# A change to a kernel

A Trainium2 kernel in raw Bass. Each change is traced through the code before it is run; then its result is given, and at the end why.

## The inputs

The reference program's inputs, by name, type and shape:

~~~text
L0_attn_a_x: float32 [8, 512, 128]
L0_attn_a_Wq: float32 [128, 128]
L0_attn_a_Wk: float32 [128, 32]
L0_attn_a_Wv: float32 [128, 32]
L0_attn_a_Wo: float32 [128, 128]
L0_attn_b_w_qkv: float32 [128, 3072]
L0_attn_b_w_out: float32 [1024, 128]
L0_attn_b_ln_g: float32 [128]
L0_attn_b_ln_b: float32 [128]
L0_attn_b_mem_beta: float32 [1, 16, 1, 1]
L0_ffn_gate_w: float32 [128, 8]
L0_ffn_gate_b: float32 [8]
L0_ffn_w1: float32 [8, 128, 512]
L0_ffn_b1: float32 [8, 512]
L0_ffn_w2: float32 [8, 512, 128]
L0_ffn_b2: float32 [8, 128]
L1_attn_a_W_in: float32 [128, 128]
L1_attn_a_b_in: float32 [128]
L1_attn_a_B_mat: float32 [128, 16]
L1_attn_a_C_mat: float32 [16, 128]
L1_attn_a_W_B: float32 [128, 128]
L1_attn_a_b_B: float32 [128]
L1_attn_a_W_D: float32 [128, 128]
L1_attn_a_b_D: float32 [128]
L1_attn_a_W_out: float32 [128, 128]
L1_attn_a_b_out: float32 [128]
L1_attn_a_W_ig: float32 [128, 16]
L1_attn_a_b_ig: float32 [16]
L1_attn_a_W_fg: float32 [128, 16]
L1_attn_a_b_fg: float32 [16]
L1_attn_a_gamma: float32 [128]
L1_attn_a_beta: float32 [128]
L1_attn_b_time_decay: float32 [128]
L1_attn_b_time_first: float32 [128]
L1_attn_b_time_mix_k: float32 [1, 1, 128]
L1_attn_b_time_mix_v: float32 [1, 1, 128]
L1_attn_b_time_mix_r: float32 [1, 1, 128]
L1_attn_b_W_key: float32 [128, 128]
L1_attn_b_W_value: float32 [128, 128]
L1_attn_b_W_receptance: float32 [128, 128]
L1_attn_b_W_output: float32 [128, 128]
L1_ffn_w_gate: int32 [384, 128]
L1_ffn_w_up: int32 [384, 128]
L1_ffn_w_down: int32 [128, 384]
~~~

## The kernel

This version passes the check below. Parts that the changes do not touch are left out, as marked.

~~~python
from contextlib import ExitStack
import math
import numpy as np
import concourse.bass as bass
from concourse import mybir
P = 128
B, T = 8, 512
N = B * T
F32, BF16 = mybir.dt.float32, mybir.dt.bfloat16
I32 = mybir.dt.int32
ALU, ACT, AX = mybir.AluOpType, mybir.ActivationFunctionType, mybir.AxisListType
HID = 384
HC = HID // P
FREE = 2
ONE = 1
def start_counters(nc, counters):
    with nc.Block() as block:
        @block.sync
        def _(sp):
            for counter in counters:
                sp.sem_inc(counter, ONE)
def batch(b):
    return bass.ds(b * T, T) if not isinstance(b, int) else slice(b * T, b * T + T)
# ... lines 24 to 81 left out
def tail_layer(nc, s, ctx, done, tag):
    counters = []
    def sem(name):
        counters.append(nc.alloc_semaphore(name=f"{tag}_{name}"))
        return counters[-1]
# ... lines 87 to 93 left out
    consts, folded, fold_kept, zeroed = sem("consts"), sem("folded"), sem("fold_kept"), sem("zeroed")
# ... lines 95 to 99 left out
    delta_ready, mixed, keys_ready, values_ready, recept_ready, v_kept, r_kept = (
# ... lines 101 to 103 left out
    parts, num_ready, den_part, den_ready, den_log, inv_ready, wkv_ready, wkv_out = (
        sem("parts"), sem("num_ready"), sem("den_part"), sem("den_ready"), sem("den_log"), sem("inv_ready"),
        sem("wkv_ready"), sem("wkv_out"))
    at = [0]
    def f32(n):
        a = at[0]
        at[0] += n
        return s.work[:, a:a + n]
    S = 16
# ... lines 113 to 115 left out
    xn = {SSM: f32(T), FFN1: f32(T), RWKV: xn_row[:, 1:T + 1], FFN2: f32(T)}
# ... lines 117 to 129 left out
    E = f32(4 * T).rearrange("p (n t) -> p n t", n=4)
# ... lines 131 to 133 left out
    turn = {SSM: 0, FFN1: 1, RWKV: 2, FFN2: 4}
# ... lines 135 to 167 left out
    bank_of = lambda *use: s.bank(slot[use] % 8)
# ... lines 169 to 188 left out
    if s.last:
        @block.sync
        def _(sp):
# ... lines 192 to 196 left out
    def _(pe):
# ... lines 198 to 202 left out
        def fold():
# ... lines 204 to 209 left out
            last = take("fold", 2)
# ... lines 211 to 300 left out
    def _(pool):
# ... lines 302 to 320 left out
    def _(act):
        def square(layer, b):
            act.wait_ge(centered[layer], ONE + b + 1)
            act.wait_ge(normed[layer], ONE + b)
            act.activation(r[layer], bank_of("center", layer, b), ACT.Square).then_inc(squared[layer], 1)
        def roots(layer, b):
            act.wait_ge(var_ready[layer], ONE + b + 1)
            act.activation(r[layer], bank_of("variance", layer, b), ACT.Ln, bias=s.eps[:, 0:1]).then_inc(logged[layer], 1)
            act.wait_ge(logged[layer], ONE + b + 1)
            act.activation(r[layer], r[layer], ACT.Exp, scale=-0.5).then_inc(rstd_ready[layer], 1)
        def keep_gates(b):
# ... lines 332 to 334 left out
            act.activation(ig, bank[0:S, :], ACT.Tanh, bias=half_b[0], scale=0.5).then_inc(gates_kept, 1)
            act.activation(fg, bank[32:32 + S, :], ACT.Tanh, bias=half_b[1], scale=0.5).then_inc(gates_kept, 1)
            act.activation(bx, bank[64:64 + S, :], ACT.Identity, bias=half_b[2], scale=0.5).then_inc(bx_kept, 1)
        def silu(layer, b):
            for c in range(HC):
                act.wait_ge(gate_ready[layer], ONE + HC * b + c + 1)
                act.wait_ge(h_ready[layer], ONE + HC * max(0, b - 1) + (c + 1 if b else 0))
                act.activation(sg[layer][:, c, :], bank_of("gate", layer, b, c), ACT.Silu).then_inc(silued[layer], 1)
        def keep_values(b):
            act.wait_ge(values_ready, ONE + b + 1)
            act.wait_ge(parts, ONE + 3 * b)
            act.activation(v, bank_of("values", b), ACT.Copy).then_inc(v_kept, 1)
        def keep_recept(b):
            act.wait_ge(recept_ready, ONE + b + 1)
            act.wait_ge(num_ready, ONE + b)
            act.activation(rec, bank_of("recept", b), ACT.Tanh, scale=0.5).then_inc(r_kept, 1)
        def tanh(b):
            act.wait_ge(pre_ready, ONE + b + 1)
            act.wait_ge(post_ready, ONE + b)
            act.activation(th, bank_of("pre", b), ACT.Tanh, bias=b_Df).then_inc(tanhed, 1)
# ... lines 355 to 358 left out
        def square2(b):
            act.wait_ge(post_ready, ONE + b + 1)
            act.wait_ge(scaled, ONE + b)
            act.activation(r2, bank_of("post", b), ACT.Square, bias=b_yc).then_inc(squared2, 1)
        def roots2(b):
            act.wait_ge(var2_ready, ONE + b + 1)
            act.activation(r2, bank_of("variance2", b), ACT.Ln, bias=s.eps[:, 0:1]).then_inc(logged2, 1)
# ... lines 366 to 407 left out
    def _(dve):
        def fold():
            dve.memset(gates_w, 0.0).then_inc(zeroed, 1)
            dve.memset(bx_w, 0.0).then_inc(zeroed, 1)
            dve.memset(hs, 0.0).then_inc(zeroed, 1)
# ... lines 413 to 416 left out
            dve.memset(negw_row, 0.0).then_inc(zeroed, 1)
            dve.wait_ge(zeroed, ONE + 4)
# ... lines 419 to 422 left out
            dve.tensor_scalar(negw_row, negw_row, w_pos, None, ALU.subtract).then_inc(zeroed, 1)
            dve.tensor_scalar(neg_w, w_pos, -1.0, None, ALU.mult).then_inc(zeroed, 1)
            dve.wait_ge(folded, ONE + 1)
            dve.tensor_copy(gates_w[:, 64:64 + S], bank_of("fold", 0)[:, 0:S]).then_inc(fold_kept, 1)
            dve.wait_ge(folded, ONE + 2)
            dve.tensor_copy(folds, bank_of("fold", 1)[:, 0:3 * P]).then_inc(fold_kept, 1)
            dve.wait_ge(folded, ONE + 3)
            last = bank_of("fold", 2)
            dve.tensor_copy(gates_f, last[:, 0:P]).then_inc(fold_kept, 1)
            dve.tensor_tensor(b_Df, last[:, P + 1:P + 2], s.b_D, ALU.add).then_inc(fold_kept, 1)
            dve.tensor_copy(b_yc, last[:, P + 2:P + 3]).then_inc(fold_kept, 1)
            dve.scalar_tensor_tensor(gates_b, last[:, P:P + 1], 0.0, s.b_gates, ALU.add, ALU.add).then_inc(fold_kept, 1)
            dve.wait_ge(fold_kept, ONE + 6)
            for n in range(3):
                last = dve.tensor_scalar(half_b[n], gates_b[32 * n:32 * n + S, :], 0.5, None, ALU.mult)
            last.then_inc(fold_kept, 1)
        def product(layer, b):
# ... lines 440 to 446 left out
            dve.tensor_tensor(xn[layer], bank_of("center", layer, b), r[layer], ALU.mult).then_inc(normed[layer], 1)
        def difference(b):
            dve.wait_ge(normed[RWKV], ONE + b + 1)
            dve.wait_ge(zeroed, ONE + 6)
            dve.tensor_tensor(delta, xn[RWKV], before_x, ALU.subtract).then_inc(delta_ready, 1)
# ... lines 452 to 465 left out
        def hidden(layer, b):
            for c in range(HC):
# ... lines 468 to 471 left out
                dve.tensor_tensor(h[layer][:, c, :], bank_of("up", layer, b, c), sg[layer][:, c, :], ALU.mult).then_inc(h_ready[layer], 1)
        def exponents_of(b):
# ... lines 474 to 480 left out
            dve.tensor_tensor(E[:, 0, :], k, now, ALU.subtract).then_inc(exponents, 1)
            dve.scalar_tensor_tensor(E[:, 1, :], before, neg_w, now, ALU.add, ALU.subtract).then_inc(exponents, 1)
            dve.wait_ge(peak_ready, ONE + b + 1)
            dve.scalar_tensor_tensor(E[:, 2, :], k, s.time_first, peak, ALU.add, ALU.subtract).then_inc(exponents, 1)
        def sums(b):
# ... lines 486 to 488 left out
            dve.wait_ge(v_kept, ONE + b + 1)
# ... lines 490 to 493 left out
        def numerator(b):
# ... lines 495 to 497 left out
            dve.tensor_tensor(peak, past, A[:, 0:T], ALU.mult).then_inc(parts, 1)
            dve.tensor_tensor(kv, own, v, ALU.mult).then_inc(parts, 1)
            dve.wait_ge(parts, ONE + 3 * b + 2)
            dve.tensor_tensor(peak, peak, kv, ALU.add).then_inc(parts, 1)
            dve.wait_ge(r_kept, ONE + b + 1)
            dve.wait_ge(parts, ONE + 3 * b + 3)
# ... lines 504 to 508 left out
        def add_wkv(b):
            dve.wait_ge(wkv_out, ONE + b + 1)
            dve.tensor_tensor(s.x[:, batch(b)], s.x[:, batch(b)], bank_of("wkv_out", b), ALU.add).then_inc(added[RWKV], 1)
        def add_down(layer, b):
            dve.wait_ge(down_ready[layer], ONE + b + 1)
            dve.tensor_tensor(s.x[:, batch(b)], s.x[:, batch(b)], bank_of("down", layer, b), ALU.add).then_inc(added[layer], 1)
        def add_ssm(b):
            dve.wait_ge(rstd2_ready, ONE + b + 1)
            dve.scalar_tensor_tensor(t_ssm, bank_of("post", b), b_yc, r2, ALU.add, ALU.mult).then_inc(scaled, 1)
            dve.wait_ge(scaled, ONE + b + 1)
            dve.wait_ge(beta_added, ONE + b + 1)
            dve.scalar_tensor_tensor(s.x[:, batch(b)], t_ssm, s.gamma, s.x[:, batch(b)], ALU.mult, ALU.add).then_inc(added[SSM], 1)
# ... lines 521 to 555 left out
                add_ssm(b[SSM])
            if on[RWKV]:
                quotient(b[RWKV])
            if on[FFN2]:
                add_down(FFN2, b[FFN2])
        dve.wait_ge(added[FFN2], ONE + B)
    return counters
# ... lines 563 to 569 stand in the diff
        counters.append(nc.alloc_semaphore(name=f"{tag}_{name}"))
# ... lines 571 to 578 stand in the diff
    def f32(n):
# ... lines 580 to 622 stand in the diff
        order = []
        for i in range(STEPS):
            for k in range(2):
                if i < MAXIMA:
                    order.append(("max", 2 * i + k))
                if 0 <= i - LAG < MAXIMA:
                    order.append(("exp", 2 * (i - LAG) + k))
        return order
    order = score_uses()
# ... lines 632 to 639 stand in the diff
    def _(sp):
        sp.dma_start(table, s.gqa_tables).then_inc(tables, 16)
        s.load_rest(sp)
        sp.wait_ge(tables, ONE + 16)
# ... lines 644 to 698 stand in the diff
                                   start=True, stop=True)
            elif name == "turn":
                pe.wait_ge(raw_ready, ONE + n + 1)
                for a in range(TILES):
                    mm = pe.transpose(misc[:, a * P:(a + 1) * P], raw[:, a * P:(a + 1) * P], s.ident)
# ... lines 704 to 710 stand in the diff
            mm.then_inc(misc_ready, 1)
# ... lines 712 to 723 stand in the diff
                misc_work(*misc_use(i))
    @block.scalar
# ... lines 726 to 749 stand in the diff
        def keep_raw(Q):
            act.wait_ge(pv_ready, ONE + 4 * Q + 4)
            if Q:
                act.wait_ge(misc_ready, ONE + use["turn", Q - 1] + 1)
            act.activation(raw, pv, ACT.Copy).then_inc(raw_ready, 1)
        def keep_out(b):
            act.wait_ge(misc_ready, ONE + use["back", b] + 1)
            act.activation(oT, misc, ACT.Copy).then_inc(o_kept, 1)
            act.wait_ge(o_kept, ONE + b + 1)
# ... lines 759 to 764 stand in the diff
                    weights(2 * (i - LAG) + k)
            if i % 8 == (LAG + 8) % 8 and 0 <= i - LAG - 8 < MAXIMA:
                keep_raw((i - LAG - 8) // 8)
            if misc_use(i):
                name, n = misc_use(i)
                if name == "keys":
                    keep_keys(n)
                elif name == "queries":
                    keep_queries(n)
                elif name == "back":
                    keep_out(n)
    @block.vector
    def _(dve):
        dve.memset(mrow, 0.0).then_inc(zeroed, 1)
        dve.memset(vaug, 0.0).then_inc(zeroed, 1)
        dve.wait_ge(zeroed, ONE + 2)
# ... lines 781 to 799 stand in the diff
            dve.wait_ge(misc_ready, ONE + use["values", b] + 1)
            if b > 1:
                dve.wait_ge(pv_ready, ONE + 16 * (b - 1))
            dve.tensor_copy(vaug[:, b % 2, :, :, 0:HD],
                            misc[:, 0:TILES * 32].rearrange("p (n g d) -> p n g d", n=TILES, g=KV)).then_inc(v_kept, 1)
            dve.wait_ge(v_kept, ONE + b + 1)
            dve.sem_inc(misc_read, 1)
        def divide(Q):
            turned = misc.rearrange("p (n i c) -> p n i c", n=TILES, i=QUAD)
            q = Q % KV
# ... lines 810 to 818 stand in the diff
        def add_out(b):
            dve.wait_ge(misc_ready, ONE + use["out", b] + 1)
            dve.tensor_tensor(s.x[:, batch(b)], s.x[:, batch(b)], misc, ALU.add).then_inc(x_added, 1)
            dve.wait_ge(x_added, ONE + b + 1)
            dve.sem_inc(misc_read, 1)
        for i in range(STEPS):
# ... lines 825 to 830 stand in the diff
                    shift(n)
                elif name == "values":
                    keep_values(n)
                elif name == "turn":
                    divide(n)
                elif name == "out":
                    add_out(n)
# ... lines 838 to 845 left out
def infini_layer(nc, s, ctx, done, tag):
    counters = []
    def sem(name):
        counters.append(nc.alloc_semaphore(name=f"{tag}_{name}"))
        return counters[-1]
# ... lines 851 to 853 left out
    v_ready, v_kept = sem("v_ready"), sem("v_kept")
    scored, masked, row_max, shifted, sm_exp = (
        sem("scored"), sem("masked"), sem("row_max"), sem("shifted"), sem("sm_exp"))
    row_sum, row_inv, weight, weighed, turned = (
        sem("row_sum"), sem("row_inv"), sem("weight"), sem("weighed"), sem("turned"))
# ... lines 859 to 866 left out
    q_ready, o_kept, ot_ready, ot_kept, out_ready, x_added = (
        sem("q_ready"), sem("o_kept"), sem("ot_ready"), sem("ot_kept"), sem("out_ready"), sem("x_added"))
    at = [0]
    def f32(n):
        a = at[0]
        at[0] += n
        return s.work[:, a:a + n]
# ... lines 874 to 878 left out
    D = f32(2 * 512).rearrange("p (i s n) -> p i s n", i=2, s=2)
# ... lines 880 to 911 left out
    part = lambda g: slice(32 * g, 32 * g + 32)
# ... lines 913 to 955 left out
    def _(sp):
        for u in range(UNITS):
            for c in range(2):
# ... lines 959 to 962 left out
                for i in range(1 + c):
                    sp.wait_ge(d_ready, cnt(u, 4, 2 * c + i + 1))
                    for st in range(2):
                        for g in range(G):
                            sp.dma_start(dch[64 * st + 32 * i:64 * st + 32 * i + 32, 256 * g:256 * g + 256],
                                         D[part(g), i, st, :]).then_inc(moved, 16)
    @block.tensor
    def _(pe):
        norm_pe(pe, s, done)
        norm_pe(pe, s, done + B, again=True)
        pe.wait_ge(affine, ONE + B)
# ... lines 974 to 980 left out
        def take(*use):
            if place[use] >= 2:
                pe.wait_ge(*given_back(turns[place[use] - 2]))
            return turn_bank(*use)
        def values(u, n):
# ... lines 986 to 990 left out
        def scores(u, j, free):
# ... lines 992 to 998 left out
            mm.then_inc(scored, 1)
# ... lines 1000 to 1055 left out
        def inner_queries(u, c):
            pe.wait_ge(turned, cnt(u, 2, 2))
            pe.wait_ge(v_kept, cnt(u, 4, 4))
# ... lines 1059 to 1071 left out
            inner(PQ, u, c, QUERY, False).then_inc(q_ready, 1)
# ... lines 1073 to 1191 left out
    def _(act):
# ... lines 1193 to 1224 left out
        def second_half_placed(u):
            act.wait_ge(d_ready, cnt(u, 4, 2))
            act.wait_ge(state_ready, cntp(u, 7, chunk(u, 0)))
            for st in range(2):
                for g in range(G):
                    last = act.activation(dch[64 * st + 32:64 * st + 64, 256 * g:256 * g + 256], D[part(g), 1, st, :], ACT.Copy)
# ... lines 1231 to 1292 left out
    def _(pool):
        def rope(u, n):
# ... lines 1295 to 1303 left out
            else:
                if p > 1:
                    pool.wait_ge(scored, cnt(u, 2, 1))
                for e in range(2):
                    last = pool.tensor_tensor(kb[half(e), p % 2, :, e, :],
# ... lines 1309 to 1312 left out
        def shift(u, j):
# ... lines 1314 to 1341 left out
    def _(dve):
# ... lines 1343 to 1425 left out
        def turn(u, j):
# ... lines 1427 to 1450 left out
        def states_added(u, c):
# ... lines 1452 to 1454 left out
            for e in range(2):
                old = state[half(e), :, :, 64 * e:64 * e + 64]
                change = s.psum[half(e), KB:KB + 2, :].rearrange("p s (c n) -> p s c n", c=CH)
                if m:
                    last = dve.tensor_tensor(old, old, change, ALU.add)
                else:
                    last = dve.tensor_copy(old, change)
# ... lines 1462 to 1538 left out
E, MC = 8, 4
# ... lines 1540 to 1545 left out
def moe_layer(nc, s, ctx, done, tag):
    counters = []
    def sem(name):
        counters.append(nc.alloc_semaphore(name=f"{tag}_{name}"))
        return counters[-1]
# ... lines 1551 to 1555 left out
    turned, xt_ready, staged, up_ready = sem("turned"), sem("xt_ready"), sem("staged"), sem("up_ready")
# ... lines 1557 to 1559 left out
    at = [0]
    def f32(n):
        a = at[0]
        at[0] += n
        return s.work[:, a:a + n]
# ... lines 1565 to 1595 left out
    def _(sp):
# ... lines 1597 to 1599 left out
        with sp.Fori(0, TILES_MOE // 2) as pair:
            t = pair * 2
            for u in range(2):
                sp.wait_ge(turned, ONE + t)
# ... lines 1604 to 1606 left out
    def _(pe):
# ... lines 1608 to 1625 left out
        pe.wait_ge(tokens_scaled, ONE + B)
        with pe.Fori(0, TILES_MOE // 2) as pair:
            t = pair * 2
            for u in range(2):
# ... lines 1630 to 1633 left out
                mm.then_inc(turned, 1)
# ... lines 1635 to 1663 left out
    def _(pool):
# ... lines 1665 to 1685 left out
    def _(act):
# ... lines 1687 to 1689 left out
        with act.Fori(0, TILES_MOE // 2) as pair:
            t = pair * 2
            for u in range(2):
                act.wait_ge(down_ready, ONE + t + u)
                act.wait_ge(up_ready, ONE + t * MC + (u * MC + 2))
                for c in range(2):
                    act.activation(h[:, u, c, :], s.bank(2 + 2 * u)[:, c * R:(c + 1) * R], ACT.Relu,
                                   bias=own[:, u, B1 + c:B1 + c + 1]).then_inc(h_act, 1)
            for u in range(2):
                act.wait_ge(down_ready, ONE + t + (u + 2))
                act.wait_ge(back_ready, ONE + t)
                act.activation(yt[:, u, :], s.bank(6 + u)[:, 0:R], ACT.Identity, bias=own[:, u, B2:B2 + 1]).then_inc(yt_ready, 1)
            for u in range(2):
                act.wait_ge(back_ready, ONE + t + (u + 1))
                act.wait_ge(out_free, ONE + t)
                act.activation(tile_out[:, u, :], s.bank(6 + u)[:, R:2 * R], ACT.Copy).then_inc(y_ready, 1)
    @block.vector
    def _(dve):
# ... lines 1708 to 1719 left out
        dve.tensor_reduce(best, score, AX.X, ALU.max).then_inc(step, 1)
        after(2)
        dve.tensor_tensor(t0, score, wide(best), ALU.subtract).then_inc(step, 1)
        dve.wait_ge(exped, ONE + 1)
        after(3)
        dve.tensor_reduce(best, t0, AX.X, ALU.add).then_inc(step, 1)
# ... lines 1726 to 1730 left out
        for is_best, pool in ((first, score), (t1, t0)):
# ... lines 1732 to 1736 left out
            dve.tensor_reduce(best, pool, AX.X, ALU.max).then_inc(step, 1)
# ... lines 1738 to 1742 left out
            dve.tensor_reduce(best, is_best, AX.X, ALU.max).then_inc(step, 1)
# ... lines 1744 to 1753 left out
        dve.tensor_reduce(best, t1, AX.X, ALU.max).then_inc(step, 1)
# ... lines 1755 to 1760 left out
        dve.tensor_reduce(weight, t0, AX.X, ALU.add).then_inc(step, 1)
        after(n + 7)
        for b in range(B):
            if b == 4:
# ... lines 1765 to 1775 left out
                dve.tensor_reduce(tiles, filled.rearrange("p (e m) -> p e m", e=E), AX.X, ALU.add).then_inc(step, 1)
# ... lines 1777 to 1779 left out
                dve.tensor_tensor(first_row, tiles_upto, tiles, ALU.subtract).then_inc(step, 1)
                dve.tensor_tensor(upto, upto, total, ALU.subtract).then_inc(step, 1)
# ... lines 1782 to 1789 left out
                dve.tensor_reduce(row_f, t0, AX.X, ALU.add).then_inc(step, 1)
# ... lines 1791 to 1799 left out
        dve.tensor_reduce(owner_f, past.rearrange("p (t e) -> p t e", e=E), AX.X, ALU.add).then_inc(step, 1)
# ... lines 1801 to 1804 left out
        with dve.Fori(0, TILES_MOE // 2) as pair:
# ... lines 1806 to 1811 left out
            for u in range(2):
                dve.wait_ge(turned, ONE + t + (u + 1))
# ... lines 1814 to 1821 left out
        for b in range(B):
            dve.wait_ge(result_turned, ONE + b + 1)
            dve.tensor_tensor(s.x[:, batch(b)], s.x[:, batch(b)], s.bank(b % 6), ALU.add).then_inc(x_added, 1)
        dve.wait_ge(x_added, ONE + B)
    return counters
def _columns(sizes):
    at, out = 0, {}
    for name, n in sizes:
        out[name] = (at, at + n)
        at += n
    return out, at
WEIGHTS, WEIGHT_COLS = _columns(
    [("avg", P), ("cent", P), ("ident", P)]
    + [("w_qkv", 3 * CH * P), ("w_out", CH * P), ("ln_g", 1), ("ln_b", 1), ("mem_beta", 4)]
    + [("rope_cos", T), ("rope_sin", T), ("causal", SEG)]
    + [("Wv", 32), ("Wo", P)]
    + [(name, P) for name in ("W_inT", "W_BT", "W_D", "W_outT", "C_mat")] + [(name, 16) for name in ("W_ig", "W_fg", "B_mat")]
    + [(name, 1) for name in ("b_in", "b_B", "b_D", "b_out", "b_gates", "gamma", "beta")]
    + [(name, P) for name in ("W_key", "W_value", "W_receptance", "W_output")]
    + [(name, 1) for name in ("time_decay", "time_first", "mix_k", "mix_v", "mix_r")]
    + [("gate_w", E), ("gate_b", E), ("low_first", E), ("high_first", E), ("before", P), ("ramp", TILES_MOE)]
)
# ... lines 1844 to 1850 stand in the diff
            return ctx.enter_context(nc.sbuf_tensor(name, shape, dt))
        def sem(name):
            return ctx.enter_context(nc.semaphore("norm_" + name))
        w = sb("w", [P, WEIGHT_COLS])
        wf = sb("wf", [P, INT_COLS])
        weight = lambda name: w[:, WEIGHTS[name][0]:WEIGHTS[name][1]]
        integer = lambda name: wf[:, INTS[name][0]:INTS[name][1]]
        s = Shared()
        s.avg, s.cent, s.ident = weight("avg"), weight("cent"), weight("ident")
# ... lines 1860 to 1869 left out
        s.low_first, s.high_first, s.before, s.ramp = weight("low_first"), weight("high_first"), weight("before"), weight("ramp")
# ... lines 1871 to 1873 left out
        s.xn = sb("xn", [P, N])
# ... lines 1875 to 1892 left out
        consts = ctx.enter_context(nc.semaphore("consts"))
        s.stored = ctx.enter_context(nc.semaphore("stored"))
        start_counters(nc, norm_counters)
        with nc.Block() as block:
            @block.sync
            def _(sp):
# ... lines 1899 to 1902 left out
            def _(dve):
# ... lines 1904 to 1917 left out
        def dequantise(dve):
            dve.tensor_scalar(wf[:, :], wi, float(np.float32(1.0 / 127.0)), None, ALU.mult).then_inc(consts, 1)
            dve.wait_ge(consts, 2)
        s.load_rest, s.clear_rows, s.rest_there, s.dequantise = load_rest, clear_rows, rest_there, dequantise
        s.out = out
        done = 0
        for n, kind in enumerate(layers):
            s.last = n == len(layers) - 1
            with ExitStack() as own:
                counters = LAYERS[kind](nc, s, own, done, f"l{n}")
            nc.all_engine_barrier()
            nc.clear_and_free_semaphores(counters)
            nc.all_engine_barrier()
            done += 2 * B if kind == "infini" else B
LAYERS = {"tail": tail_layer, "gqa": gqa_layer, "infini": infini_layer,
          "moe": moe_layer}
# ... lines 1934 to 1949 stand in the diff
    angle = (np.arange(T, dtype=np.float32)[:, None] * freqs).astype(np.float32)
    feature = np.arange(P) % ID
    cos = np.cos(angle)[:, feature // 2].T
    sin = np.sin(angle)[:, feature // 2].T * np.where(feature % 2, 1.0, -1.0).astype(np.float32)[:, None]
    row, column = np.arange(P) % SEG, np.arange(SEG)
    causal = np.where(column[None, :] <= row[:, None], np.float32(0), np.float32(-1e30))
    return cos.astype(np.float32), sin.astype(np.float32), causal.astype(np.float32)
def lay_out(i):
    f = lambda name: np.asarray(i[name])
    x = np.ascontiguousarray(f("L0_attn_a_x").reshape(N, P).T)
    avg = np.full((P, P), 1.0 / P, np.float32)
    col = lambda a: np.concatenate([a.reshape(-1, 1), np.zeros((P - a.size, 1), a.dtype)])
    rows = lambda a: np.concatenate([a, np.zeros((P - a.shape[0], a.shape[1]), a.dtype)])
    parts = {"avg": avg, "cent": np.eye(P, dtype=np.float32) - avg, "ident": np.eye(P, dtype=np.float32)}
    parts["w_qkv"] = f("L0_attn_b_w_qkv")
    parts["w_out"] = f("L0_attn_b_w_out").reshape(CH, P, P).transpose(1, 0, 2).reshape(P, CH * P)
    parts["ln_g"], parts["ln_b"] = col(f("L0_attn_b_ln_g")), col(f("L0_attn_b_ln_b"))
    gate = f("L0_attn_b_mem_beta").reshape(2, G, 2).transpose(1, 0, 2).reshape(G, 1, 4)
    parts["mem_beta"] = np.broadcast_to(gate, (G, 32, 4)).reshape(P, 4)
    parts["rope_cos"], parts["rope_sin"], parts["causal"] = infini_constants()
    for name in ("Wv", "Wo"):
        parts[name] = f("L0_attn_a_" + name)
    for name in ("W_D", "W_ig", "W_fg", "B_mat"):
        parts[name] = f("L1_attn_a_" + name)
    for name in ("W_in", "W_B", "W_out"):
        parts[name + "T"] = f("L1_attn_a_" + name).T
    parts["C_mat"] = rows(f("L1_attn_a_C_mat"))
    for name in ("b_in", "b_B", "b_D", "b_out", "gamma", "beta"):
        parts[name] = col(f("L1_attn_a_" + name))
# ... lines 1979 to 1982 left out
        parts[name] = f("L1_attn_b_" + name).T
    for name in ("time_decay", "time_first"):
        parts[name] = col(f("L1_attn_b_" + name))
# ... lines 1986 to 1997 left out
        wd.T.reshape(HC, P, P).transpose(1, 0, 2).reshape(P, HID)], axis=1)
# ... lines 1999 to 2017 left out
~~~

## The check

Each version is built for the chip and then run in the instruction-level simulator with its race detector on. The run must end, and the outputs must be finite and agree with the reference within bounds. A version can fail by a data race, a semaphore race, a deadlock, NaN or inf, wrong values, a read of memory that it has not written, or a refusal by the build. The simulator fills memory that was never written with NaN and refuses most reads of bytes that still belong to an earlier tile. The race detector takes semaphore waits and drains, with what follows from them, as order. Queue order serves between TensorE's matmuls and transposes, except in the row-tile case below; on another engine it does not order a compute instruction's write after an earlier compute instruction's read, whatever the distance. It also counts as data races, when nothing orders them, two engines on one PSUM bank and 32-partition quadrant, reads included; two matmuls from different row tiles of one tiling mode into one bank and quadrant; and two Pool instructions in which different Q7 cores both read or both write the same 16 partitions, the cores being counted from each operand's start partition. A wait on an engine's compute instruction covers its earlier compute instructions. Most reads of SBUF or PSUM bytes last written under another tensor's name are refused, padding included.

## Change 1, to the kernel above

~~~diff
--- before.py
+++ after.py
@@ -563,7 +563,7 @@
 HEADS, KV, HD = 16, 4, 8
 QUAD = HEADS // KV
 TILES = T // P
-SLOPE_ROW, MAX_ROW = 2 * HD, 2 * HD + 1
+SLOPE_ROW, MAX_ROW = 3 * HD, 3 * HD + 3
 def gqa_layer(nc, s, ctx, done, tag):
     counters = []
     def sem(name):
@@ -571,8 +571,10 @@
         return counters[-1]
     tables, zeroed = sem("tables"), sem("zeroed")
     misc_ready, misc_read = sem("misc_ready"), sem("misc_read")
-    k_kept, k_ready, q_kept, q_shifted = sem("k_kept"), sem("k_ready"), sem("q_kept"), sem("q_shifted")
+    k_kept, k_parts, k_ready = sem("k_kept"), sem("k_parts"), sem("k_ready")
+    q_kept, q_parts, q_ready, q_shifted = sem("q_kept"), sem("q_parts"), sem("q_ready"), sem("q_shifted")
     scored, maxed, keyed, exped = sem("scored"), sem("maxed"), sem("keyed"), sem("exped")
+    max_parts = sem("max_parts")
     v_kept, pv_ready, raw_ready = sem("v_kept"), sem("pv_ready"), sem("raw_ready")
     inv_ready, divided, o_kept, x_added = sem("inv_ready"), sem("divided"), sem("o_kept"), sem("x_added")
     at = [0]
@@ -580,43 +582,53 @@
         a = at[0]
         at[0] += n
         return s.work[:, a:a + n]
+    def bf16(n):
+        return f32(n // 2).bitcast(BF16)
     table = f32(GQA_COLS)
     part_of = lambda name: table[:, GQA[name][0]:GQA[name][1]]
     Wq = part_of("Wq").rearrange("p (q n) -> p q n", q=KV)
-    Wk = part_of("Wk").rearrange("p (a n) -> p a n", a=2)
-    slopes, key_rows = part_of("slopes"), part_of("key_rows")
-    qop = f32(3 * T).rearrange("p (a t) -> p a t", a=3)
-    kop = f32(4 * T).rearrange("p (b a t) -> p b a t", b=2, a=2)
+    Wk, slopes, key_rows = part_of("Wk"), part_of("slopes"), part_of("key_rows")
+    q_high, q_mid, k_high, k_mid = (part_of("masks")[:, n:n + 1] for n in range(4))
+    ident_b = bf16(P)
+    q_raw, k_raw = f32(2 * T).rearrange("p (a t) -> p a t", a=2), f32(T)
+    q_rest, k_rest = f32(T), f32(T)
+    q_high_part, q_mid_part, k_high_part, k_mid_part = (bf16(T) for _ in range(4))
+    QBUF = 4
+    qop = bf16(QBUF * 2 * T).rearrange("p (a n t) -> p a n t", a=QBUF, n=2)
+    kop = bf16(2 * 2 * T).rearrange("p (b n t) -> p b n t", b=2, n=2)
     vaug = f32(2 * TILES * KV * 32).rearrange("p (b n g c) -> p b n g c", b=2, n=TILES, g=KV)
-    mrow = f32(2 * T).rearrange("p (a n c) -> p a n c", a=2, n=TILES)
+    mx = f32(2 * 16).rearrange("p (a n i) -> p a n i", a=2, n=TILES)
+    mrest = f32(16).rearrange("p (n i) -> p n i", n=TILES)
+    mrow = bf16(2 * T).rearrange("p (a n i c) -> p a n i c", a=2, n=TILES, i=QUAD)
     E = f32(2 * QUAD * T).rearrange("p (a i t) -> p a i t", a=2, i=QUAD)
     raw = f32(T)
     inv = f32(16).rearrange("p (n i) -> p n i", n=TILES)
-    on = f32(T).rearrange("p (n h d) -> p n h d", n=TILES, h=HEADS)
+    on = f32(2 * T).rearrange("p (b n h d) -> p b n h d", b=2, n=TILES, h=HEADS)
     oT = f32(T)
     assert at[0] <= s.work.shape[1]
     misc, pv = s.bank(7), s.bank(6)
     rows = lambda r: slice(32 * r, 32 * r + 32)
-    QUADS, LAG = B * KV, 11
+    QUADS, LAG = B * KV, 13
     MAXIMA = 8 * QUADS
-    STEPS = 8 * (QUADS - 1) + 25
+    STEPS = 8 * (QUADS - 1) + 29
     placed = {}
     for Q in range(QUADS):
-        placed[8 * Q + 8] = "shift", Q
-        placed[8 * Q + 20] = "turn", Q
-        if Q:
-            placed[8 * Q - 2] = "queries", Q
-        if Q % 2 == 0 and Q:
-            placed[8 * Q - 6] = "keys", Q // 2
+        last = Q == QUADS - 1
+        placed[8 * Q + 10] = "shift", Q
+        placed[8 * Q + 24] = "turn", Q
+        if Q > 1:
+            placed[8 * Q - 10] = "queries", Q
         if Q % KV == 0:
-            placed[8 * Q + 5] = "values", Q // KV
+            placed[8 * Q + 12] = "values", Q // KV
+            if Q:
+                placed[8 * Q - 12] = "keys", Q // KV
         if Q % KV == KV - 1:
-            placed[8 * Q + (26 if Q < QUADS - 1 else 22)] = "back", Q // KV
-            placed[8 * Q + (42 if Q < QUADS - 1 else 24)] = "out", Q // KV
-    assert len(placed) == 2 * QUADS + QUADS - 1 + 2 * B - 1 + 3 * B
+            placed[8 * Q + (26 if last else 36)] = "back", Q // KV
+            placed[8 * Q + (28 if last else 44)] = "out", Q // KV
+    assert len(placed) == 2 * QUADS + QUADS - 2 + B - 1 + 3 * B
     misc_use = placed.get
     use = {}
-    for name in [("keys", 0), ("queries", 0)] + [misc_use(i) for i in range(STEPS)]:
+    for name in [("keys", 0), ("queries", 0), ("queries", 1)] + [misc_use(i) for i in range(STEPS)]:
         if name:
             use[name] = len(use)
     def score_uses():
@@ -632,8 +644,7 @@
     RING = 6
     slot = {name: n for n, name in enumerate(order)}
     bank_of = lambda which, n: s.bank(slot[which, n] % RING)
-    max_head = lambda n: n // 2 % 2 * 2 + n % 2
-    exp_head = max_head
+    head = lambda n: n // 2 % 2 * 2 + n % 2
     start_counters(nc, counters)
     block = ctx.enter_context(nc.Block())
     @block.sync
@@ -644,55 +655,114 @@
     @block.gpsimd
     def _(pool):
         pool.wait_ge(tables, ONE + 16)
+        pool.wait_ge(zeroed, ONE + 4)
+        def key_operands(b):
+            high, mid = k_high_part, k_mid_part
+            pool.wait_ge(k_kept, ONE + b + 1)
+            pool.tensor_tensor(k_raw, k_raw, key_rows, ALU.add).then_inc(k_parts, 1)
+            pool.wait_ge(k_parts, ONE + 4 * b + 1)
+            pool.tensor_scalar(high, k_raw, k_high, None, ALU.mult).then_inc(k_parts, 1)
+            pool.wait_ge(k_parts, ONE + 4 * b + 2)
+            pool.tensor_tensor(k_rest, k_raw, high, ALU.subtract).then_inc(k_parts, 1)
+            pool.wait_ge(k_parts, ONE + 4 * b + 3)
+            if b > 1:
+                pool.wait_ge(keyed, ONE + 64 * (b - 1))
+            pool.tensor_copy(kop[:, b % 2, 0, :], k_rest).then_inc(k_ready, 1)
+            pool.wait_ge(k_ready, ONE + 2 * b + 1)
+            pool.tensor_scalar(mid, kop[:, b % 2, 0, :], k_mid, None, ALU.mult).then_inc(k_parts, 1)
+            pool.wait_ge(k_parts, ONE + 4 * b + 4)
+            pool.tensor_tensor(kop[:, b % 2, 1, :], k_rest, mid, ALU.subtract).then_inc(k_ready, 1)
+        def query_operands(Q):
+            high, mid = q_high_part, q_mid_part
+            pool.wait_ge(q_kept, ONE + Q + 1)
+            pool.tensor_scalar(high, q_raw[:, Q % 2, :], q_high, None, ALU.mult).then_inc(q_parts, 1)
+            pool.wait_ge(q_parts, ONE + 3 * Q + 1)
+            pool.tensor_tensor(q_rest, q_raw[:, Q % 2, :], high, ALU.subtract).then_inc(q_parts, 1)
+            pool.wait_ge(q_parts, ONE + 3 * Q + 2)
+            if Q >= QBUF:
+                pool.wait_ge(keyed, ONE + 16 * (Q - QBUF + 1))
+            pool.tensor_copy(qop[:, Q % QBUF, 0, :], q_rest).then_inc(q_ready, 1)
+            pool.wait_ge(q_ready, ONE + 2 * Q + 1)
+            pool.tensor_scalar(mid, qop[:, Q % QBUF, 0, :], q_mid, None, ALU.mult).then_inc(q_parts, 1)
+            pool.wait_ge(q_parts, ONE + 3 * Q + 3)
+            pool.tensor_tensor(qop[:, Q % QBUF, 1, :], q_rest, mid, ALU.subtract).then_inc(q_ready, 1)
+        def maximum_parts(Q):
+            high, mid, low = (mrow[:, Q % 2, :, :, MAX_ROW + n] for n in range(3))
+            pool.wait_ge(maxed, ONE + 16 * Q + 16)
+            if Q > 1:
+                pool.wait_ge(misc_ready, ONE + use["shift", Q - 2] + 1)
+            pool.tensor_copy(high, mx[:, Q % 2, :, :]).then_inc(max_parts, 1)
+            pool.wait_ge(max_parts, ONE + 4 * Q + 1)
+            pool.tensor_tensor(mrest, mx[:, Q % 2, :, :], high, ALU.subtract).then_inc(max_parts, 1)
+            pool.wait_ge(max_parts, ONE + 4 * Q + 2)
+            pool.tensor_copy(mid, mrest).then_inc(max_parts, 1)
+            pool.wait_ge(max_parts, ONE + 4 * Q + 3)
+            pool.tensor_tensor(low, mrest, mid, ALU.subtract).then_inc(max_parts, 1)
+        key_operands(0)
+        query_operands(0)
+        query_operands(1)
         s.clear_rows(pool)
-        for n in range(2 * B):
-            pool.wait_ge(k_kept, ONE + n + 1)
-            pool.tensor_tensor(kop[:, n // 2 % 2, n % 2, :], kop[:, n // 2 % 2, n % 2, :], key_rows, ALU.add).then_inc(k_ready, 1)
+        for i in range(STEPS):
+            if i % 8 == 0 and 0 < i <= MAXIMA:
+                maximum_parts(i // 8 - 1)
+            if misc_use(i):
+                name, n = misc_use(i)
+                if name == "keys":
+                    key_operands(n)
+                elif name == "queries":
+                    query_operands(n)
     @block.tensor
     def _(pe):
         norm_pe(pe, s, done)
         s.rest_there(pe)
         pe.wait_ge(tables, ONE + 16)
-        pe.wait_ge(zeroed, ONE + 3)
+        pe.wait_ge(zeroed, ONE + 4)
         def bank_free(which, n):
             if slot[which, n] >= RING:
                 user, m = order[slot[which, n] - RING]
                 pe.wait_ge(maxed if user == "max" else exped, ONE + m + 1)
-        def query_scores(n):
-            Q, r, qt = n // 16, max_head(n), n % 16 // 4
+        def query_scores(n, part):
+            Q, r, qt = n // 16, head(n), n % 16 // 4
             if n % 16 == 0:
-                pe.wait_ge(q_kept, ONE + Q + 1)
-                pe.wait_ge(k_ready, ONE + Q // 2 + 1)
-            bank_free("max", n)
-            pe.matmul(bank_of("max", n), qop[rows(r), Q % 3, qt * P:(qt + 1) * P], kop[rows(r), Q // 4 % 2, Q // 2 % 2, :],
-                      start=True, stop=True, tile_position=(32 * r, 0)).then_inc(scored, 1)
-        def key_scores(n):
-            Q, r, kt = n // 16, exp_head(n), n % 16 // 4
+                pe.wait_ge(q_ready, ONE + 2 * Q + part + 1)
+                pe.wait_ge(k_ready, ONE + 2 * (Q // KV) + part + 1)
+            if part == 0:
+                bank_free("max", n)
+            mm = pe.matmul(bank_of("max", n), qop[rows(r), Q % QBUF, part, qt * P:(qt + 1) * P], kop[rows(r), Q // KV % 2, part, :],
+                           start=part == 0, stop=part == 1, tile_position=(32 * r, 0))
+            if part == 1:
+                mm.then_inc(scored, 1)
+        def key_scores(n, part):
+            Q, r, kt = n // 16, head(n), n % 16 // 4
             if n % 16 == 0:
                 pe.wait_ge(q_shifted, ONE + Q + 1)
-            bank_free("exp", n)
-            pe.matmul(bank_of("exp", n), kop[rows(r), Q // 4 % 2, Q // 2 % 2, kt * P:(kt + 1) * P], qop[rows(r), Q % 3, :],
-                      start=True, stop=True, tile_position=(32 * r, 0)).then_inc(keyed, 1)
+            if part == 0:
+                bank_free("exp", n)
+            mm = pe.matmul(bank_of("exp", n), kop[rows(r), Q // KV % 2, part, kt * P:(kt + 1) * P], qop[rows(r), Q % QBUF, part, :],
+                           start=part == 0, stop=part == 1, tile_position=(32 * r, 0))
+            if part == 1:
+                mm.then_inc(keyed, 1)
         def weighed_values(n):
             Q, kt = n // 4, n % 4
             pe.wait_ge(exped, ONE + 4 * n + 4)
             if kt == 0:
                 pe.wait_ge(raw_ready, ONE + Q)
-                pe.wait_ge(v_kept, ONE + Q // 4 + 1)
+                pe.wait_ge(v_kept, ONE + Q // KV + 1)
             for i in range(QUAD):
-                mm = pe.matmul(pv[rows(i), :], vaug[:, Q // 4 % 2, kt, Q % 4, :], E[:, kt % 2, i, :],
+                mm = pe.matmul(pv[rows(i), :], vaug[:, Q // KV % 2, kt, i, :], E[:, kt % 2, i, :],
                                start=kt == 0, stop=kt == TILES - 1)
             mm.then_inc(pv_ready, 1)
         def misc_work(name, n):
             pe.wait_ge(misc_read, ONE + use[name, n])
             if name == "keys":
-                mm = pe.matmul(misc, Wk[:, n % 2, :], s.xn[:, batch(n // 2)], start=True, stop=True)
+                mm = pe.matmul(misc, Wk, s.xn[:, batch(n)], start=True, stop=True)
             elif name == "queries":
-                mm = pe.matmul(misc, Wq[:, n % 4, :], s.xn[:, batch(n // 4)], start=True, stop=True)
+                mm = pe.matmul(misc, Wq[:, n % KV, :], s.xn[:, batch(n // KV)], start=True, stop=True)
             elif name == "shift":
-                pe.wait_ge(maxed, ONE + 16 * n + 16)
+                pe.wait_ge(max_parts, ONE + 4 * n + 4)
                 for a in range(TILES):
-                    mm = pe.transpose(misc[:, a * P:(a + 1) * P], mrow[:, n % 2, a, :], s.ident)
+                    mm = pe.matmul(misc[:, a * P:(a + 1) * P], mrow[:, n % 2, a, :, :].rearrange("p i c -> p (i c)"), ident_b,
+                                   start=True, stop=True)
             elif name == "values":
                 for a in range(TILES):
                     mm = pe.matmul(misc[:, 32 * a:32 * a + 32], s.xn[:, n * T + a * P:n * T + (a + 1) * P], s.Wv,
@@ -704,7 +774,7 @@
             elif name == "back":
                 pe.wait_ge(divided, ONE + 4 * n + 4)
                 for a in range(TILES):
-                    mm = pe.transpose(misc[:, a * P:(a + 1) * P], on[:, a, :, :].rearrange("p h d -> p (h d)"), s.ident)
+                    mm = pe.transpose(misc[:, a * P:(a + 1) * P], on[:, n % 2, a, :, :].rearrange("p h d -> p (h d)"), s.ident)
             else:
                 pe.wait_ge(o_kept, ONE + n + 1)
                 mm = pe.matmul(misc, s.Wo, oT, start=True, stop=True)
@@ -712,12 +782,14 @@
         pe.wait_ge(s.normed, ONE + done + B)
         misc_work("keys", 0)
         misc_work("queries", 0)
+        misc_work("queries", 1)
         for i in range(STEPS):
-            for k in range(2):
-                if i < MAXIMA:
-                    query_scores(2 * i + k)
-                if 0 <= i - LAG < MAXIMA:
-                    key_scores(2 * (i - LAG) + k)
+            for part in range(2):
+                for k in range(2):
+                    if i < MAXIMA:
+                        query_scores(2 * i + k, part)
+                    if 0 <= i - LAG < MAXIMA:
+                        key_scores(2 * (i - LAG) + k, part)
             if (i - LAG) % 2 == 0 and 0 <= i - LAG - 2 < MAXIMA:
                 weighed_values((i - LAG - 2) // 2)
             if misc_use(i):
@@ -726,24 +798,23 @@
     def _(act):
         norm_act(act, s, done)
         act.wait_ge(tables, ONE + 16)
-        def keep_keys(n):
-            b, a = n // 2, n % 2
-            act.wait_ge(misc_ready, ONE + use["keys", n] + 1)
-            if b > 1:
-                act.wait_ge(keyed, ONE + 16 * (4 * (b - 2) + 2 * a + 2))
-            act.activation(kop[:, b % 2, a, :], misc, ACT.Copy).then_inc(k_kept, 1)
-            act.wait_ge(k_kept, ONE + n + 1)
+        def keep_keys(b):
+            act.wait_ge(misc_ready, ONE + use["keys", b] + 1)
+            if b:
+                act.wait_ge(k_parts, ONE + 4 * b - 1)
+            act.activation(k_raw, misc, ACT.Copy).then_inc(k_kept, 1)
+            act.wait_ge(k_kept, ONE + b + 1)
             act.sem_inc(misc_read, 1)
         def keep_queries(Q):
             act.wait_ge(misc_ready, ONE + use["queries", Q] + 1)
-            if Q > 2:
-                act.wait_ge(keyed, ONE + 16 * (Q - 2))
-            act.activation(qop[:, Q % 3, :], misc, ACT.Identity, bias=slopes[:, Q % 4:Q % 4 + 1],
+            if Q > 1:
+                act.wait_ge(q_parts, ONE + 3 * (Q - 2) + 2)
+            act.activation(q_raw[:, Q % 2, :], misc, ACT.Identity, bias=slopes[:, Q % KV:Q % KV + 1],
                            scale=HD ** -0.5).then_inc(q_kept, 1)
             act.wait_ge(q_kept, ONE + Q + 1)
             act.sem_inc(misc_read, 1)
         def weights(n):
-            Q, r, kt = n // 16, exp_head(n), n % 16 // 4
+            Q, r, kt = n // 16, head(n), n % 16 // 4
             act.wait_ge(keyed, ONE + n + 1)
             act.wait_ge(pv_ready, ONE + max(0, 4 * Q + kt - 1))
             act.activation(E[:, kt % 2, r, :], bank_of("exp", n), ACT.Exp).then_inc(exped, 1)
@@ -759,6 +830,7 @@
             act.sem_inc(misc_read, 1)
         keep_keys(0)
         keep_queries(0)
+        keep_queries(1)
         for i in range(STEPS):
             if 0 <= i - LAG < MAXIMA:
                 for k in range(2):
@@ -781,19 +853,18 @@
         dve.memset(vaug[:, :, :, :, HD:HD + 1], 1.0).then_inc(zeroed, 1)
         norm_dve(dve, s, done)
         s.rest_there(dve)
-        s.dequantise(dve)
-        dve.wait_ge(zeroed, ONE + 3)
+        dve.tensor_copy(ident_b, s.ident).then_inc(zeroed, 1)
+        dve.wait_ge(zeroed, ONE + 4)
         def maxima(n):
-            Q, r, qt = n // 16, max_head(n), n % 16 // 4
+            Q, r, qt = n // 16, head(n), n % 16 // 4
             if n % 16 == 0 and Q > 1:
-                dve.wait_ge(misc_ready, ONE + use["shift", Q - 2] + 1)
+                dve.wait_ge(max_parts, ONE + 4 * (Q - 1))
             dve.wait_ge(scored, ONE + n + 1)
-            dve.tensor_reduce(mrow[:, Q % 2, qt, 32 * r + MAX_ROW:32 * r + MAX_ROW + 1], bank_of("max", n), AX.X,
-                              ALU.max).then_inc(maxed, 1)
+            dve.tensor_reduce(mx[:, Q % 2, qt, r:r + 1], bank_of("max", n), AX.X, ALU.max).then_inc(maxed, 1)
         def shift(Q):
             dve.wait_ge(misc_ready, ONE + use["shift", Q] + 1)
             dve.wait_ge(scored, ONE + 16 * Q + 16)
-            dve.tensor_tensor(qop[:, Q % 3, :], qop[:, Q % 3, :], misc, ALU.subtract).then_inc(q_shifted, 1)
+            dve.tensor_tensor(qop[:, Q % QBUF, 1, :], qop[:, Q % QBUF, 1, :], misc, ALU.subtract).then_inc(q_shifted, 1)
             dve.wait_ge(q_shifted, ONE + Q + 1)
             dve.sem_inc(misc_read, 1)
         def keep_values(b):
@@ -810,9 +881,9 @@
             dve.wait_ge(misc_ready, ONE + use["turn", Q] + 1)
             dve.reciprocal(inv, turned[:, :, :, HD]).then_inc(inv_ready, 1)
             dve.wait_ge(inv_ready, ONE + Q + 1)
-            if Q >= KV and q == 0:
-                dve.wait_ge(misc_ready, ONE + use["back", Q // KV - 1] + 1)
-            dve.tensor_tensor(on[:, :, q * QUAD:(q + 1) * QUAD, :], turned[:, :, :, 0:HD],
+            if Q >= 2 * KV and q == 0:
+                dve.wait_ge(misc_ready, ONE + use["back", Q // KV - 2] + 1)
+            dve.tensor_tensor(on[:, Q // KV % 2, :, :, :].rearrange("p n (i q) d -> p n i q d", q=KV)[:, :, :, q, :], turned[:, :, :, 0:HD],
                               inv.unsqueeze(3).to_broadcast([P, TILES, QUAD, HD]), ALU.mult).then_inc(divided, 1)
             dve.wait_ge(divided, ONE + Q + 1)
             dve.sem_inc(misc_read, 1)
@@ -825,6 +896,8 @@
             if i < MAXIMA:
                 for k in range(2):
                     maxima(2 * i + k)
+            if i == 4:
+                s.dequantise(dve)
             if misc_use(i):
                 name, n = misc_use(i)
                 if name == "shift":
@@ -1844,7 +1917,7 @@
 INTS, INT_COLS = _columns([("wgate", HID), ("wup", HID), ("wdown", HID)])
 class Shared:
     pass
-GQA, GQA_COLS = _columns([("Wq", KV * P), ("Wk", 2 * P), ("slopes", KV), ("key_rows", T)])
+GQA, GQA_COLS = _columns([("Wq", KV * P), ("Wk", P), ("slopes", KV), ("masks", 4), ("key_rows", T)])
 def build(nc, x_in, weights, ints, gqa_tables, expert_w, out, layers):
     with ExitStack() as ctx:
         def sb(name, shape, dt=F32):
@@ -1934,16 +2007,25 @@
 def gqa_constants(Wq, Wk):
     start = 2.0 ** (-2.0 ** (-(math.log2(HEADS) - 3)))
     slope = np.array([start * start ** i for i in range(HEADS)], dtype=np.float32)
+    eight_bits = lambda a: (a.view(np.uint32) & np.uint32(0xFFFF0000)).view(np.float32)
+    high = eight_bits(slope)
+    mid = eight_bits(slope - high)
+    slope_parts = (high, mid, slope - high - mid)
     parts = {name: np.zeros((P, b - a), np.float32) for name, (a, b) in GQA.items()}
-    for q in range(KV):
-        for i in range(QUAD):
-            head, at = QUAD * q + i, 32 * i
-            parts["Wq"][:, q * P + at + q % 2 * HD:][:, 0:HD] = Wq[:, head * HD:(head + 1) * HD]
-            parts["Wk"][:, q // 2 * P + at + q % 2 * HD:][:, 0:HD] = Wk[:, q * HD:(q + 1) * HD]
-            parts["slopes"][at + SLOPE_ROW, q] = slope[head]
+    masks = parts["masks"]
     for i in range(QUAD):
-        parts["key_rows"][32 * i + SLOPE_ROW] = np.arange(T)
-        parts["key_rows"][32 * i + MAX_ROW] = 1
+        at = 32 * i
+        for c in range(3):
+            rows = slice(at + c * HD, at + (c + 1) * HD)
+            parts["Wk"][:, rows] = Wk[:, i * HD:(i + 1) * HD]
+            for q in range(KV):
+                parts["Wq"][:, q * P:(q + 1) * P][:, rows] = Wq[:, (QUAD * i + q) * HD:(QUAD * i + q + 1) * HD]
+            masks[rows] = ((0, 0, 1, 1), (0, 1, 0, 1), (1, 1, 0, 0))[c]
+            for q in range(KV):
+                parts["slopes"][at + SLOPE_ROW + c, q] = slope_parts[c][QUAD * i + q]
+            masks[at + SLOPE_ROW + c] = (0, 1, 0, 1)
+            parts["key_rows"][at + SLOPE_ROW + c] = np.arange(T) - T // 2
+            parts["key_rows"][at + MAX_ROW + c] = 1
     return np.concatenate([parts[name] for name in GQA], axis=1)
 def infini_constants():
     freqs = np.float32(10000.0) ** (-np.arange(0, ID, 2, dtype=np.float32) / np.float32(ID))
~~~

### Trace

1. Hunks in order.
- Constants: SLOPE_ROW 24, MAX_ROW 27.
- Semaphores: k_parts, q_parts, q_ready and max_parts are added.
- Buffers: bf16 qop (4 buffers, 2 parts), kop (2 by 2), mrow and ident_b; fp32 q_raw, k_raw, q_rest, k_rest, mx and mrest; `on` doubled.
- Schedule: LAG 13, new `placed`.
- Pool: three splitting helpers run from the step loop, with clear_rows after the prologue.
- PE: two-part scores, shift by bf16 matmul, and vaug indexed by i.
- ACT: keep_keys and keep_queries go to raw buffers.
- DVE: ident_b copy, dequantise at i == 4, maxima into mx, shift on part 1, new head layout in `on`.
- Host: masks, Wk, Wq, slopes, key_rows.

2. Space. Table is 512+128+4+4+512 = 1160. Then ident_b 64, raws 1536, rests 1024, four parts 1024, qop 2048, kop 1024, vaug 1024, mx and mrest 48, mrow 512, E 4096, raw 512, inv 16, on 1024, oT 512. The sum is 15624 columns against 12564 before. The width of `s.work` is on left-out lines, so nothing follows for the assert; it stays a small risk.

3. Is the arithmetic of the split right? In c=0 (masks 0,0,1,1), qop is (qh, qh) and kop is (km, kl). In c=1 (0,1,0,1), qop is (qh, qm) and kop is (kh, km). In c=2 (1,1,0,0), qop is (qm, ql) and kop is (kh, kh). The sum is qh(kh+km+kl) + qm(kh+km) + ql·kh, which is near fp32. Slope rows 24..26 have masks (0,1,0,1): kop part 0 is the position −256..255, exact in 8 significant bits, and part 1 is 0. The query side holds the three slope parts. The −256 offset adds one constant per query, which softmax cancels.

4. Max rows 27..29 have zero masks. k_raw is 1 there, so kop parts are (1, 1); qop parts are (0, 0). The shift subtracts misc from part 1 only, so high+mid+low is subtracted once. Each part is already bf16 and 0 − part is exact. Other mrow columns are 0 from `dve.memset(mrow, 0.0)`, so feature rows stay unchanged.

5. Heads. Row group i holds key head i and query head 4i+q. Values use `kt, i`, and `on` is written at "(i q)" with the same q. Shapes on both sides are [128, 4, 4, 8]. Consistent.

6. Does `placed` collide? Shift is 2 mod 8, turn 0, queries 6. Modulo 32, keys are 20, values 12, back 28 and out 4. Last back is 248+26 = 274 (last shift is 258) and last out is 276, below STEPS 277. The count is 32+32+30+7+24 = 125, and the assert gives 64+30+7+24 = 125.

7. PSUM ring. Each steady step takes four consecutive slots of six banks, so the four open two-part groups sit in four banks. Part 0 has start=True and clears only its own bank; part 1 adds from the same row tile. Both `bank_free` calls come before part 0. The previous user's reader has finished through maxed or exped, which also orders a former row tile. No conflict. Only part 1 increments scored or keyed, so the counts stay 16 per quad.

8. Pool key chain. k_parts goes up four per batch: add, high, rest, mid. For b=1, `keep_keys` waits ONE+3, which is the rest instruction, the last reader of k_raw. The kop reuse at b=2 waits keyed ONE+64, meaning quads 0..3 are scored; their maxima matmuls came earlier on PE. Keys b are placed at 32b−12, while the needed scores end at step 32b−20, so no cycle.

9. Pool query chain. q_parts goes up three per Q. keep_queries(2) waits ONE+2, covering both q_raw[0] readers. Could q_rest be overwritten while the last subtract of Q still reads it? Before its write, Q+1 waits q_parts ONE+3(Q+1)+1, an increment by a later Pool instruction, which covers the subtract. For q_high_part the reader is covered by `ONE + 3 * Q + 2`. For q_mid_part the same later waits serve.

10. qop reuse. Q=4 waits keyed ONE+16, quad 0 done. Those matmuls waited for q_shifted, so the DVE write is ordered too. Queries Q are placed at 8Q−10; the needed keyed matmuls end at 8(Q−4)+20 = 8Q−12. The margin is positive, also at Q=31: 238 against 236.

11. Maxima. maximum_parts(Q) runs at step 8Q+8 after maxed 16Q+16, and shift is at 8Q+10. mx reuse at Q=2 waits max_parts ONE+4, quad 0 finished. mrow reuse waits for the shift of Q−2. mrest is rewritten only after a wait on the new high instruction, covering the old low. Quad 31 has its parts at i=256, allowed by `i <= MAXIMA`.

12. shift writes qop part 1 after scored 16Q+16. PE had waited q_ready 2Q+2 before part 1, so Pool's write is ordered as well. key_scores of Q begin at 8Q+13 behind q_shifted.

13. Values and output. values b is at 32b+12, first used at 32b+15. vaug reuse waits pv_ready 16(b−1), reached at step 32b−19. keep_raw(Q) is at 8Q+21 and turn at 8Q+24. Back b is at 32b+60, after turn 32b+48. `on` with two buffers waits for back b−2, at 32b−4, before the divide at 32b+24. out 6 (260) precedes back 7 (274), so oT is safe. The last weighed_values runs at i=269.

14. Prologue. PE, ACT and Pool agree on keys 0, queries 0, queries 1. misc_read steps one by one. Zeroed reaches four with the ident_b copy; PE waits for it, so the matmul on ident_b reads written bytes. Both operands of that shift matmul are bf16, output fp32 into bank 7.

15. Moved calls. Pool now waits zeroed ONE+4 before `s.clear_rows(pool)`, and DVE passes `s.rest_there` before its fourth zeroed. If rest_there needed clear_rows, that would be a cycle, but both bodies are left out. The dequantise body needs consts 2 and writes wf, which no printed gqa line reads. Where `wi` lives is not printed either.

16. Legality. GpSimd touches no PSUM: the operands of its splitting helpers are all in work. Its mask operands are [128,1] fp32. The max reduce now writes fp32 mx. VectorE's shift has one PSUM input and writes SBUF. Every Pool operand starts at partition 0, so Q7 cores keep their own partitions, and each dependent pair has the semaphore wait that the Trainium skill's "GPSIMD Engine Reference" asks for only across cores.

17. Weighing. No printed line yields a fault. The riskiest new access is the reuse of qop by Pool while PE and DVE use it, closed by `pool.wait_ge(keyed, ONE + 16 * (Q - QBUF + 1))`. What remains is unseen: the width of work, and the bodies of clear_rows and rest_there. The forecast is a pass.

Verdict before the run: it passes the check (chance of passing: 77 in 100).

### Result

The version passed the check. It also gave the right result on a Trainium2 chip.

## Why change 1 passed

A near version deadlocked:

~~~text
DeadlockException: Deadlock detected!
simulate(): machine quiescent with 20 timeline(s) still parked — deadlock:
  Core 0: PE waits for DVE, DVE waits for PE.
  The program has branches, so an instruction said to be still to come may never run.
  Core 0: PE is stuck at I-1800 (Matmult, kernel.py:732): l0_maxed (Sem124) is 115 and must be >= 116. DVE I-7666 (TensorReduce, kernel.py:864) woul
~~~

From that version to this one:

~~~diff
--- before.py
+++ after.py
@@ -604,6 +604,5 @@
     raw = f32(T)
     inv = f32(16).rearrange("p (n i) -> p n i", n=TILES)
-    on = f32(T).rearrange("p (n h d) -> p n h d", n=TILES, h=HEADS)
-    on_by_quad = on.rearrange("p n (i q) d -> p n i q d", q=KV)
+    on = f32(2 * T).rearrange("p (b n h d) -> p b n h d", b=2, n=TILES, h=HEADS)
     oT = f32(T)
     assert at[0] <= s.work.shape[1]
@@ -776,5 +775,5 @@
                 pe.wait_ge(divided, ONE + 4 * n + 4)
                 for a in range(TILES):
-                    mm = pe.transpose(misc[:, a * P:(a + 1) * P], on[:, a, :, :].rearrange("p h d -> p (h d)"), s.ident)
+                    mm = pe.transpose(misc[:, a * P:(a + 1) * P], on[:, n % 2, a, :, :].rearrange("p h d -> p (h d)"), s.ident)
             else:
                 pe.wait_ge(o_kept, ONE + n + 1)
@@ -883,7 +882,7 @@
             dve.reciprocal(inv, turned[:, :, :, HD]).then_inc(inv_ready, 1)
             dve.wait_ge(inv_ready, ONE + Q + 1)
-            if Q >= KV and q == 0:
-                dve.wait_ge(misc_ready, ONE + use["back", Q // KV - 1] + 1)
-            dve.tensor_tensor(on_by_quad[:, :, :, q, :], turned[:, :, :, 0:HD],
+            if Q >= 2 * KV and q == 0:
+                dve.wait_ge(misc_ready, ONE + use["back", Q // KV - 2] + 1)
+            dve.tensor_tensor(on[:, Q // KV % 2, :, :, :].rearrange("p n (i q) d -> p n i q d", q=KV)[:, :, :, q, :], turned[:, :, :, 0:HD],
                               inv.unsqueeze(3).to_broadcast([P, TILES, QUAD, HD]), ALU.mult).then_inc(divided, 1)
             dve.wait_ge(divided, ONE + Q + 1)
~~~

The easiest place to break is the reuse of `on`. DVE runs `divide(4)` at step 8·4+24 = 56, but PE issues `back` 0 only at 8·3+36 = 60.

The near version had one `on`, so `divide(4)` waited for `misc_ready` of `back` 0. By then DVE had finished maxima 0 to 113 (steps 0 to 56), which makes `l0_maxed` ONE+114 = 115, the printed value. At step 58 PE's `bank_free("max", 117)` looks six slots back in the ring, finds maximum 114 and needs ONE+115 = 116. DVE computes that maximum only at step 57, behind the blocked divide. PE therefore never reaches step 60. The message gives both directions of the wait; it cuts off before naming DVE's awaited semaphore, so the divide is read from the code.

Here `on` has two buffers, and `if Q >= 2 * KV and q == 0:` waits for `back` of `Q // KV - 2`. The first such wait is `divide(8)` at step 88, for `back` 0 at step 60. In general the divide is at 32b+24 and the awaited transpose at 32b−4, 28 steps earlier.

The deciding rule comes from the code: both engines run the step loop in order, and the six-bank ring keeps PE only a step or so ahead of DVE's maxima.

The trace in hindsight. The forecast was right. Step 13 decided it: it set `back` b−2 at 32b−4 against the divide at 32b+24; the near version's form of this wait, for `back` b−1, is the one that deadlocked. The trace named Pool's reuse of `qop` as the riskiest access; it holds, but `on` was the place the near version broke. The pass settles the doubts on left-out lines: the 15624 columns fit `s.work` (step 2), and the moved `clear_rows` and `dequantise` calls form no cycle with `rest_there` (step 15).

To carry over. When a change moves steps in a software-pipelined schedule shared by several in-order engines, compare for each buffer-reuse wait the waiter's step with the step that issues the awaited instruction. If the latter is later by more than the bank ring lets the producer run ahead, the wait deadlocks; doubling the buffer, as here, is one cure.
